# A change to a kernel

A Trainium2 kernel in Tile for eight cores. Each change is traced through the code before it is run; then its result is given, and at the end why.

## The inputs

From the reference program:

~~~python
kernel_name = 'mk_adaln_ffn_d1_seqx_r4_00b0e8'
~~~

The reference program's inputs, by name, type and shape, before any split over the cores:

~~~text
x: bfloat16 [32, 64, 1024]
cond_128: bfloat16 [32, 128]
fside_S_0: bfloat16 [64]
L0_cond_weight: bfloat16 [64, 16, 9]
L0_cond_c_weight: bfloat16 [64, 128]
L0_ffn_W: bfloat16 [1024, 1024]
L0_ffn_b: bfloat16 [1024]
L0_ffn_A: bfloat16 [4, 8, 1024]
L0_ffn_Bm: bfloat16 [4, 1024, 8]
L0_ffn_Wr: bfloat16 [4, 1024]
~~~

## The kernel

This version passes the check below.

~~~python
import numpy as np
import ml_dtypes
import concourse.bass as bass
from concourse import mybir
from concourse.libnrt import (
    PhysicalAddress,
    get_dma_mask_from_physical,
    logical_to_physical_core_id,
)
BF = mybir.dt.bfloat16
F32 = mybir.dt.float32
ACTF = mybir.ActivationFunctionType
ALU = mybir.AluOpType
AX = mybir.AxisListType
NS = 4
C = 64
L = 1024
LB = 1032
LT = 8
GROUPS = [list(range(8))]
def input_shard_spec():
    r = ("core_a", "core_b", "hbm")
    return {"x": (r, None, None), "cond_128": (r, None)}
def kernel(tc, ins, outs):
    nc = tc.nc
    x, cond, side = ins["x"], ins["cond_128"], ins["fside_S_0"]
    cw, ccw = ins["L0_cond_weight"], ins["L0_cond_c_weight"]
    W, b, A, Bm, Wr = (ins["L0_ffn_" + k] for k in ("W", "b", "A", "Bm", "Wr"))
    out = outs[0]
    consts = np.zeros((128, 132), dtype=np.float32)
    consts[:, :128] = np.eye(128)
    for p in range(64):
        consts[p, 128 + p // 16] = 1.0
    ctab = nc.inline_tensor(consts.astype(ml_dtypes.bfloat16), name="ctab")
    with tc.tile_pool(name="sb", bufs=1) as sb, \
            tc.tile_pool(name="ps", bufs=1, space=bass.MemoryType.PSUM) as ps:
        cst = sb.tile([128, 132], BF, name="cst")
        wn = sb.tile([64, 144], BF, name="wn")
        xs = sb.tile([128, NS, LB], BF, name="xs")
        xn = sb.tile([128, 2, L], BF, name="xn")
        sm = sb.tile([128, 128], BF, name="sm")
        srow = sb.tile([1, 64], BF, name="srow")
        ga_n = sb.tile([36, L], BF, name="ga_n")
        b_n = sb.tile([128, 4, 8, 8], BF, name="b_n")
        bt = sb.tile([33, L], BF, name="bt")
        wnat = [sb.tile([128, L], BF, name=f"wnat{i}") for i in range(8)]
        nc.vector.memset(xs[0:64, :, 0:4], 0.0)
        nc.vector.memset(xs[0:64, :, 1028:1032], 0.0)
        nc.vector.memset(xs[64:128, :, 0:3], 0.0)
        nc.vector.memset(xs[64:128, :, 1027:1032], 0.0)
        nc.sync.dma_start(out=wn[:], in_=cw.rearrange("o c k -> o (c k)"))
        nc.scalar.dma_start(out=cst[:], in_=ctab[:, :])
        for n in range(NS):
            nc.sync.dma_start(out=xs[0:64, n, 4:1028], in_=x[n])
            nc.scalar.dma_start(out=xs[64:128, n, 3:1027], in_=x[n])
        nc.gpsimd.dma_start(out=sm[0:64, :], in_=ccw[:, :])
        nc.gpsimd.dma_start(out=sm[64:68, :], in_=cond[:, :])
        nc.gpsimd.dma_start(out=srow[:], in_=side.rearrange("(a c) -> a c", a=1))
        nc.gpsimd.dma_start(out=ga_n[0:32, :], in_=A.rearrange("e r i -> (e r) i"))
        nc.gpsimd.dma_start(out=ga_n[32:36, :], in_=Wr[:, :])
        for i in range(8):
            nc.sync.dma_start(out=wnat[i][:], in_=W[i * 128:(i + 1) * 128, :])
        nc.gpsimd.dma_start(out=b_n[:], in_=Bm.rearrange("e (p j) r -> p e j r", j=8))
        nc.gpsimd.dma_start(out=bt[32:33, :], in_=b.rearrange("(a c) -> a c", a=1))
        nc.gpsimd.dma_start(
            out=xn[:], in_=x.rearrange("(t n) c l -> (n c) t l", t=2))
        ident = cst[:, 0:128]
        wexp = sb.tile([64, 10, 4, 16], BF, name="wexp")
        wk = sb.tile([128, 5, 64], BF, name="wk")
        nc.vector.memset(wexp[:, 9], 0.0)
        wv = wn[:].rearrange("o (c k) -> o k c", k=9)
        mk32 = sb.tile([64, 4], F32, name="mk32")
        nc.vector.tensor_copy(mk32[:], cst[0:64, 128:132])
        for g in range(4):
            nc.vector.tensor_scalar(
                out=wexp[:, 0:9, g, :], in0=wv, scalar1=mk32[:, g:g + 1],
                scalar2=None, op0=ALU.mult)
        pw = ps.tile([128, 5, 64], BF, name="pw", tag="pt", bufs=3)
        for m in range(5):
            nc.tensor.transpose(
                pw[:, m, :],
                wexp[:, 2 * m:2 * m + 2].rearrange("o s g c -> o (s g c)"),
                cst[0:64, 0:64])
        nc.vector.tensor_copy(wk[:], pw[:])
        smT = sb.tile([128, 68], BF, name="smT")
        pm = ps.tile([128, 68], BF, name="pm", tag="pt", bufs=3)
        nc.tensor.transpose(pm[:], sm[0:68, :], cst[0:68, 0:68])
        nc.vector.tensor_copy(smT[:], pm[:])
        condb = sb.tile([128, NS, 128], BF, name="condb")
        nc.vector.tensor_copy(
            condb[:], smT[:, 64:68].unsqueeze(2).to_broadcast([128, NS, 128]))
        ones = sb.tile([1, 128], BF, name="ones")
        nc.vector.memset(ones[:], 1.0)
        pb = ps.tile([128, NS, 64], F32, name="pb", tag="pc", bufs=2)
        for n in range(NS):
            nc.tensor.matmul(pb[:, n, :], condb[:, n, :], smT[:, 0:64], start=True, stop=False)
            nc.tensor.matmul(pb[:, n, :], ones[:], srow[:], start=False, stop=True)
        beta = sb.tile([128, NS, 64], F32, name="beta")
        nc.vector.tensor_copy(beta[:], pb[:])
        yT = sb.tile([128, LT, NS, 64], BF, name="yT")
        for lp in range(LT // 2):
            pc = ps.tile([128, 2, NS, 64], F32, name="pc", tag="pc", bufs=2)
            for j in range(2):
                lt = 2 * lp + j
                for n in range(NS):
                    for m in range(5):
                        nc.tensor.matmul(
                            pc[:, j, n, :],
                            xs[:, n, lt * 128 + 2 * m:lt * 128 + 2 * m + 128],
                            wk[:, m, :], start=(m == 0), stop=(m == 4))
                nc.vector.tensor_tensor(
                    out=yT[:, lt], in0=pc[:, j], in1=beta[:], op=ALU.add)
        gaT = sb.tile([128, LT, 36], BF, name="gaT")
        pg = ps.tile([128, LT, 36], BF, name="pg", tag="pt", bufs=3)
        for lt in range(LT):
            nc.tensor.transpose(pg[:, lt, :], ga_n[:, lt * 128:(lt + 1) * 128], cst[0:36, 0:36])
        nc.vector.tensor_copy(gaT[:], pg[:])
        b_p = sb.tile([128, 8, 4, 8], BF, name="b_p")
        nc.vector.tensor_copy(b_p[:], b_n[:].rearrange("p e j r -> p j e r"))
        pbt = ps.tile([32, 8, 128], BF, name="pbt", tag="pt", bufs=3)
        for j in range(8):
            nc.tensor.transpose(
                pbt[:, j, :], b_p[:, j].rearrange("p e r -> p (e r)"), ident)
        nc.scalar.copy(
            bt[0:32, :].rearrange("k (p j) -> k j p", j=8), pbt[:])
        WT = sb.tile([128, LT, 8, 128], BF, name="WT")
        def wtrans(ot):
            pt = ps.tile([128, LT, 128], BF, name="ptw", tag="pt", bufs=3)
            for lt in range(LT):
                nc.tensor.transpose(pt[:, lt, :], wnat[ot][:, lt * 128:(lt + 1) * 128], ident)
            nc.scalar.copy(WT[:, :, ot, :], pt[:])
        wtrans(0)
        wtrans(1)
        pgt = ps.tile([128, 2, 36], F32, name="pgt", tag="pc", bufs=2)
        for t in range(2):
            for lt in range(LT):
                nc.tensor.matmul(
                    pgt[:, t, :],
                    yT[:, lt, 2 * t:2 * t + 2, :].rearrange("p n c -> p (n c)"),
                    gaT[:, lt, :], start=(lt == 0), stop=(lt == LT - 1))
        gs = sb.tile([128, 2, 36], F32, name="gs")
        nc.vector.tensor_copy(gs[:], pgt[:])
        mx = sb.tile([128, 2, 1], F32, name="mx")
        nc.vector.tensor_reduce(out=mx[:], in_=gs[:, :, 32:36], axis=AX.X, op=ALU.max)
        dl = sb.tile([128, 2, 4], F32, name="dl")
        nc.vector.tensor_tensor(
            out=dl[:], in0=gs[:, :, 32:36], in1=mx[:].to_broadcast([128, 2, 4]),
            op=ALU.subtract)
        ex = sb.tile([128, 2, 4], F32, name="ex")
        nc.scalar.activation(ex[:], dl[:], ACTF.Exp)
        sme = sb.tile([128, 2, 1], F32, name="sme")
        nc.vector.tensor_reduce(out=sme[:], in_=ex[:], axis=AX.X, op=ALU.add)
        rs = sb.tile([128, 2, 1], F32, name="rs")
        nc.vector.reciprocal(rs[:], sme[:])
        gt = sb.tile([128, 2, 4], F32, name="gt")
        nc.vector.scalar_tensor_tensor(
            out=gt[:], in0=ex[:], scalar=2.0, in1=rs[:].to_broadcast([128, 2, 4]),
            op0=ALU.mult, op1=ALU.mult)
        pr = sb.tile([128, 2, 4, 8], BF, name="pr")
        nc.vector.tensor_tensor(
            out=pr[:], in0=gs[:, :, 0:32].rearrange("p t (e r) -> p t e r", e=4),
            in1=gt[:].unsqueeze(3).to_broadcast([128, 2, 4, 8]), op=ALU.mult)
        prT = sb.tile([33, 2, 128], BF, name="prT")
        nc.vector.memset(prT[32:33], 1.0)
        ppt = ps.tile([32, 2, 128], BF, name="ppt", tag="pt", bufs=3)
        for t in range(2):
            nc.tensor.transpose(ppt[:, t, :], pr[:, t].rearrange("p e r -> p (e r)"), ident)
        nc.vector.tensor_copy(prT[0:32], ppt[:])
        osb = [[sb.tile([128, 512], BF, name=f"osb{h}{t}") for t in range(2)] for h in range(2)]
        recv = [[sb.tile([128, 8, 512], BF, name=f"rv{h}{t}") for t in range(2)] for h in range(2)]
        for h in range(2):
            for ot in range(4 * h, 4 * h + 4):
                if ot >= 2:
                    wtrans(ot)
            for t in range(2):
                po = ps.tile([128, 512], F32, name="po", tag="po", bufs=3)
                for lt in range(LT):
                    nc.tensor.matmul(
                        po[:], yT[:, lt, 2 * t:2 * t + 2, :].rearrange("p n c -> p (n c)"),
                        WT[:, lt, 4 * h:4 * h + 4, :].rearrange("p a c -> p (a c)"),
                        start=(lt == 0), stop=False)
                nc.tensor.matmul(
                    po[:], prT[:, t, :], bt[:, h * 512:(h + 1) * 512], start=False, stop=True)
                nc.vector.tensor_tensor(
                    out=osb[h][t][:], in0=po[:], in1=xn[:, t, h * 512:(h + 1) * 512], op=ALU.add)
        ov = out.rearrange("(r t n) c l -> (n c) r t l", t=2, n=2)
        flat = [(h, t) for h in range(2) for t in range(2)]
        with tc.collective(
            replica_groups=GROUPS, sems=4,
            shared_outs=[recv[h][t][:] for h, t in flat],
        ) as cc:
            for arm in tc.SwitchCoreId([mybir.EngineType.Pool, mybir.EngineType.SP], n=256):
                rank = arm.logical % 8
                if rank == 0:
                    cc.wait_entry_barrier(synchronizes=[])
                    for k, (h, t) in enumerate(flat):
                        cc.wait_inc(cc.sems[k], 80, acquire=[recv[h][t][:]])
                    for k, (h, t) in enumerate(flat):
                        nc.sync.dma_start(
                            out=ov[:, 0, t, h * 512:(h + 1) * 512], in_=osb[h][t][:])
                        nc.sync.dma_start(
                            out=ov[:, 1:8, t, h * 512:(h + 1) * 512], in_=recv[h][t][:, 1:8, :])
                    continue
                dst = logical_to_physical_core_id(
                    arm.logical - rank, arm.node_id_4, trn_type="TRN2")
                pa = PhysicalAddress.from_phys(dst)
                full = get_dma_mask_from_physical(arm.pa.phys, dst)
                for k, (h, t) in enumerate(flat):
                    cc.remote_dma(
                        recv[h][t][:, rank, :], osb[h][t][:], remote_sem=cc.sems[k],
                        pid=pa.pnc, routing_id=pa.rid, dma_engine_mask=full)
~~~

## The check

Each version is built for the chip and then run in the instruction-level simulator with its race detector on. The run must end, and the outputs must be finite and agree with the reference within bounds. A version can fail by a data race, a semaphore race, a deadlock, NaN or inf, wrong values, a read of memory that it has not written, or a refusal by the build. The simulator fills memory that was never written with NaN and refuses most reads of bytes that still belong to an earlier tile. Tile gives a tile its slot at its first write; tiles of one tag take their slots in the order in which the code first writes them, while other ready work may be reordered; a deadlock over slots is found when the kernel is built. The race detector takes semaphore waits and drains, with what follows from them, as order. Queue order serves between TensorE's matmuls and transposes, except in the row-tile case below; on another engine it does not order a compute instruction's write after an earlier compute instruction's read, whatever the distance. It also counts as data races, when nothing orders them, two engines on one PSUM bank and 32-partition quadrant, reads included; two matmuls from different row tiles of one tiling mode into one bank and quadrant; and two Pool instructions in which different Q7 cores both read or both write the same 16 partitions, the cores being counted from each operand's start partition. A wait on an engine's compute instruction covers its earlier compute instructions. Most reads of SBUF or PSUM bytes last written under another tensor's name are refused, padding included.

## Change 1, to the kernel above

~~~diff
--- before.py
+++ after.py
@@ -12,200 +12,286 @@
 ACTF = mybir.ActivationFunctionType
 ALU = mybir.AluOpType
 AX = mybir.AxisListType
-NS = 4
-C = 64
+POOL = mybir.EngineType.Pool
+SP = mybir.EngineType.SP
 L = 1024
 LB = 1032
-LT = 8
 GROUPS = [list(range(8))]
+NARM = 256
+CW = 256
 def input_shard_spec():
-    r = ("core_a", "core_b", "hbm")
-    return {"x": (r, None, None), "cond_128": (r, None)}
+    pair = ("core_a", "core_b")
+    every = ("core_a", "core_b", "hbm")
+    return {
+        "x": (pair, None, None),
+        "cond_128": (every, None),
+        "L0_ffn_W": ("hbm", None),
+        "L0_ffn_b": ("hbm",),
+        "L0_ffn_Bm": (None, "hbm", None),
+    }
+def route(arm, rank):
+    dst = logical_to_physical_core_id(
+        arm.logical - arm.logical % 8 + rank, arm.node_id_4, trn_type="TRN2")
+    pa = PhysicalAddress.from_phys(dst)
+    return dict(pid=pa.pnc, routing_id=pa.rid,
+                dma_engine_mask=get_dma_mask_from_physical(arm.pa.phys, dst))
 def kernel(tc, ins, outs):
     nc = tc.nc
     x, cond, side = ins["x"], ins["cond_128"], ins["fside_S_0"]
     cw, ccw = ins["L0_cond_weight"], ins["L0_cond_c_weight"]
     W, b, A, Bm, Wr = (ins["L0_ffn_" + k] for k in ("W", "b", "A", "Bm", "Wr"))
     out = outs[0]
-    consts = np.zeros((128, 132), dtype=np.float32)
+    consts = np.zeros((128, 164), dtype=np.float32)
     consts[:, :128] = np.eye(128)
     for p in range(64):
         consts[p, 128 + p // 16] = 1.0
+        consts[p, 132 + p % 32] = 1.0
     ctab = nc.inline_tensor(consts.astype(ml_dtypes.bfloat16), name="ctab")
     with tc.tile_pool(name="sb", bufs=1) as sb, \
             tc.tile_pool(name="ps", bufs=1, space=bass.MemoryType.PSUM) as ps:
-        cst = sb.tile([128, 132], BF, name="cst")
+        cst = sb.tile([128, 164], BF, name="cst")
         wn = sb.tile([64, 144], BF, name="wn")
-        xs = sb.tile([128, NS, LB], BF, name="xs")
-        xn = sb.tile([128, 2, L], BF, name="xn")
+        xs = [sb.tile([128, 2, LB], BF, name=f"xs{t}") for t in range(2)]
+        xr = [sb.tile([128, 2, 512], BF, name=f"xr{s}") for s in range(2)]
         sm = sb.tile([128, 128], BF, name="sm")
         srow = sb.tile([1, 64], BF, name="srow")
         ga_n = sb.tile([36, L], BF, name="ga_n")
-        b_n = sb.tile([128, 4, 8, 8], BF, name="b_n")
-        bt = sb.tile([33, L], BF, name="bt")
-        wnat = [sb.tile([128, L], BF, name=f"wnat{i}") for i in range(8)]
-        nc.vector.memset(xs[0:64, :, 0:4], 0.0)
-        nc.vector.memset(xs[0:64, :, 1028:1032], 0.0)
-        nc.vector.memset(xs[64:128, :, 0:3], 0.0)
-        nc.vector.memset(xs[64:128, :, 1027:1032], 0.0)
-        nc.sync.dma_start(out=wn[:], in_=cw.rearrange("o c k -> o (c k)"))
+        b_n = sb.tile([128, 4, 4, 8], BF, name="b_n")
+        bt = sb.tile([33, 512], BF, name="bt")
+        wnat = [sb.tile([128, 2, L], BF, name=f"wnat{i}") for i in range(2)]
+        wz = sb.tile([128, 512], BF, name="wz")
+        nc.vector.memset(wz[:], 0.0)
+        for t in range(2):
+            nc.vector.memset(xs[t][:, :, 0:4], 0.0)
+            nc.vector.memset(xs[t][:, :, 1027:1032], 0.0)
+        nc.scalar.preload_act_table(ACTF.Exp)
+        nc.scalar.dma_start(out=wn[:], in_=cw.rearrange("o c k -> o (c k)"))
         nc.scalar.dma_start(out=cst[:], in_=ctab[:, :])
-        for n in range(NS):
-            nc.sync.dma_start(out=xs[0:64, n, 4:1028], in_=x[n])
-            nc.scalar.dma_start(out=xs[64:128, n, 3:1027], in_=x[n])
+        for arm in tc.SwitchCoreId([POOL, SP], n=NARM):
+            h = arm.logical % 2
+            def load_x(eng, t, gp, s):
+                q = gp * 64 + s * 32
+                n0 = 4 * h + 2 * t
+                eng.dma_start(
+                    out=xs[t][q:q + 32, :, 4 - s:1028 - s],
+                    in_=x[n0:n0 + 2, gp * 32:gp * 32 + 32, :].rearrange("n c l -> c n l"))
+            def load_w(i):
+                nc.sync.dma_start(
+                    out=wnat[i][:],
+                    in_=W[i * 256:(i + 1) * 256, :].rearrange("(a p) l -> p a l", p=128))
+            load_x(nc.sync, 0, 0, 0)
+            load_x(nc.gpsimd, 0, 1, 0)
+            load_x(nc.sync, 0, 0, 1)
+            load_x(nc.gpsimd, 0, 1, 1)
+            load_w(0)
+            load_x(nc.sync, 1, 0, 0)
+            load_x(nc.gpsimd, 1, 1, 0)
+            load_x(nc.sync, 1, 0, 1)
+            load_x(nc.gpsimd, 1, 1, 1)
+            load_w(1)
+            for s in range(2):
+                g = h ^ s
+                nc.sync.dma_start(
+                    out=xr[s][:],
+                    in_=x[4 * g:4 * g + 4, :, h * 512:(h + 1) * 512]
+                    .rearrange("(t n) c l -> (n c) t l", t=2))
         nc.gpsimd.dma_start(out=sm[0:64, :], in_=ccw[:, :])
         nc.gpsimd.dma_start(out=sm[64:68, :], in_=cond[:, :])
         nc.gpsimd.dma_start(out=srow[:], in_=side.rearrange("(a c) -> a c", a=1))
         nc.gpsimd.dma_start(out=ga_n[0:32, :], in_=A.rearrange("e r i -> (e r) i"))
         nc.gpsimd.dma_start(out=ga_n[32:36, :], in_=Wr[:, :])
-        for i in range(8):
-            nc.sync.dma_start(out=wnat[i][:], in_=W[i * 128:(i + 1) * 128, :])
-        nc.gpsimd.dma_start(out=b_n[:], in_=Bm.rearrange("e (p j) r -> p e j r", j=8))
+        nc.gpsimd.dma_start(out=b_n[:], in_=Bm.rearrange("e (p j) r -> p e j r", j=4))
         nc.gpsimd.dma_start(out=bt[32:33, :], in_=b.rearrange("(a c) -> a c", a=1))
-        nc.gpsimd.dma_start(
-            out=xn[:], in_=x.rearrange("(t n) c l -> (n c) t l", t=2))
         ident = cst[:, 0:128]
-        wexp = sb.tile([64, 10, 4, 16], BF, name="wexp")
-        wk = sb.tile([128, 5, 64], BF, name="wk")
-        nc.vector.memset(wexp[:, 9], 0.0)
+        pwarm = ps.tile([128, 512], F32, name="pwarm", tag="po", bufs=2)
+        for i in range(7):
+            nc.tensor.matmul(pwarm[:], wz[:, 0:128], wz[:], start=True, stop=True)
+        wexp = sb.tile([64, 2, 11, 32], BF, name="wexp")
+        mk32 = sb.tile([64, 4], F32, name="mk32")
+        nc.vector.memset(wexp[:, :, 0], 0.0)
+        nc.vector.memset(wexp[:, :, 10], 0.0)
+        nc.vector.tensor_copy(mk32[:], cst[0:64, 128:132])
         wv = wn[:].rearrange("o (c k) -> o k c", k=9)
-        mk32 = sb.tile([64, 4], F32, name="mk32")
-        nc.vector.tensor_copy(mk32[:], cst[0:64, 128:132])
         for g in range(4):
-            nc.vector.tensor_scalar(
-                out=wexp[:, 0:9, g, :], in0=wv, scalar1=mk32[:, g:g + 1],
-                scalar2=None, op0=ALU.mult)
-        pw = ps.tile([128, 5, 64], BF, name="pw", tag="pt", bufs=3)
-        for m in range(5):
-            nc.tensor.transpose(
-                pw[:, m, :],
-                wexp[:, 2 * m:2 * m + 2].rearrange("o s g c -> o (s g c)"),
-                cst[0:64, 0:64])
-        nc.vector.tensor_copy(wk[:], pw[:])
+            dst = wexp[:, g // 2, 1:10, (g % 2) * 16:(g % 2) * 16 + 16]
+            if g % 2 == 0:
+                nc.vector.tensor_scalar(
+                    out=dst, in0=wv, scalar1=mk32[:, g:g + 1], scalar2=None, op0=ALU.mult)
+            else:
+                nc.scalar.activation(dst, wv, ACTF.Copy, scale=mk32[:, g:g + 1])
+        pw = ps.tile([128, 10, 32], F32, name="pw", tag="pt", bufs=2)
+        for gp in range(2):
+            for d in range(10):
+                nc.tensor.matmul(
+                    pw[gp * 64:gp * 64 + 64, d, :],
+                    wexp[:, gp, d:d + 2, :].rearrange("o s c -> o (s c)"),
+                    cst[0:64, 132:164], start=True, stop=True)
+        t2 = sb.tile([128, 6, 4, 32], BF, name="t2")
+        for r in range(4):
+            m0 = r // 2
+            d0 = 1 - r % 2
+            src = pw[:, d0:d0 + 9:2, :]
+            if r % 2 == 0:
+                nc.vector.tensor_copy(t2[:, m0:m0 + 5, r, :], src)
+            else:
+                nc.scalar.copy(t2[:, m0:m0 + 5, r, :], src)
         smT = sb.tile([128, 68], BF, name="smT")
-        pm = ps.tile([128, 68], BF, name="pm", tag="pt", bufs=3)
+        pm = ps.tile([128, 68], BF, name="pm", tag="pt", bufs=2)
         nc.tensor.transpose(pm[:], sm[0:68, :], cst[0:68, 0:68])
         nc.vector.tensor_copy(smT[:], pm[:])
-        condb = sb.tile([128, NS, 128], BF, name="condb")
+        condb = sb.tile([128, 4, 128], BF, name="condb")
         nc.vector.tensor_copy(
-            condb[:], smT[:, 64:68].unsqueeze(2).to_broadcast([128, NS, 128]))
+            condb[:], smT[:, 64:68].unsqueeze(2).to_broadcast([128, 4, 128]))
         ones = sb.tile([1, 128], BF, name="ones")
         nc.vector.memset(ones[:], 1.0)
-        pb = ps.tile([128, NS, 64], F32, name="pb", tag="pc", bufs=2)
-        for n in range(NS):
+        pb = ps.tile([128, 4, 64], F32, name="pb", tag="pt", bufs=2)
+        for n in range(4):
             nc.tensor.matmul(pb[:, n, :], condb[:, n, :], smT[:, 0:64], start=True, stop=False)
             nc.tensor.matmul(pb[:, n, :], ones[:], srow[:], start=False, stop=True)
-        beta = sb.tile([128, NS, 64], F32, name="beta")
-        nc.vector.tensor_copy(beta[:], pb[:])
-        yT = sb.tile([128, LT, NS, 64], BF, name="yT")
-        for lp in range(LT // 2):
-            pc = ps.tile([128, 2, NS, 64], F32, name="pc", tag="pc", bufs=2)
-            for j in range(2):
-                lt = 2 * lp + j
-                for n in range(NS):
-                    for m in range(5):
-                        nc.tensor.matmul(
-                            pc[:, j, n, :],
-                            xs[:, n, lt * 128 + 2 * m:lt * 128 + 2 * m + 128],
-                            wk[:, m, :], start=(m == 0), stop=(m == 4))
-                nc.vector.tensor_tensor(
-                    out=yT[:, lt], in0=pc[:, j], in1=beta[:], op=ALU.add)
-        gaT = sb.tile([128, LT, 36], BF, name="gaT")
-        pg = ps.tile([128, LT, 36], BF, name="pg", tag="pt", bufs=3)
-        for lt in range(LT):
-            nc.tensor.transpose(pg[:, lt, :], ga_n[:, lt * 128:(lt + 1) * 128], cst[0:36, 0:36])
-        nc.vector.tensor_copy(gaT[:], pg[:])
-        b_p = sb.tile([128, 8, 4, 8], BF, name="b_p")
-        nc.vector.tensor_copy(b_p[:], b_n[:].rearrange("p e j r -> p j e r"))
-        pbt = ps.tile([32, 8, 128], BF, name="pbt", tag="pt", bufs=3)
-        for j in range(8):
-            nc.tensor.transpose(
-                pbt[:, j, :], b_p[:, j].rearrange("p e r -> p (e r)"), ident)
-        nc.scalar.copy(
-            bt[0:32, :].rearrange("k (p j) -> k j p", j=8), pbt[:])
-        WT = sb.tile([128, LT, 8, 128], BF, name="WT")
+        beta = sb.tile([128, 4, 2, 32], F32, name="beta")
+        nc.vector.tensor_copy(beta[:].rearrange("p n g c -> p n (g c)"), pb[:])
+        yT = [sb.tile([128, 8, 2, 2, 32], BF, name=f"yT{t}") for t in range(2)]
+        yS = [sb.tile([128, 8, 128], BF, name=f"yS{t}") for t in range(2)]
+        prT = [sb.tile([33, 128], BF, name=f"prT{t}") for t in range(2)]
+        prS = [sb.tile([33, 128], BF, name=f"prS{t}") for t in range(2)]
+        for t in range(2):
+            nc.vector.memset(prT[t][32:33], 1.0)
+            nc.vector.memset(prS[t][32:33], 1.0)
+        gaT = sb.tile([128, 8, 36], BF, name="gaT")
+        WT = sb.tile([128, 8, 4, 128], BF, name="WT")
+        NCH = 512 // CW
+        recv = [sb.tile([128, 8, CW], BF, name=f"rv{k}") for k in range(4 * NCH)]
+        def conv(t):
+            for hh in range(2):
+                pc = [ps.tile([128, 4, 2, 32], F32, name=f"pc{gp}", tag=f"pc{gp}", bufs=2)
+                      for gp in range(2)]
+                for n in range(2):
+                    for m in (1, 2, 3, 4, 0, 5):
+                        for gp in range(2):
+                            r0, r1 = (0, 2) if m == 0 else (2, 4) if m == 5 else (0, 4)
+                            o = 512 * hh + 2 * m
+                            nc.tensor.matmul(
+                                pc[gp][:, r0:r1, n, :],
+                                xs[t][gp * 64:gp * 64 + 64, n, o:o + 509:4],
+                                t2[gp * 64:gp * 64 + 64, m, r0:r1, :],
+                                start=(m == 1), stop=(m == 5), skip_group_check=True)
+                for gp in range(2):
+                    nc.vector.tensor_tensor(
+                        out=yT[t][:, 4 * hh:4 * hh + 4, :, gp, :], in0=pc[gp][:],
+                        in1=beta[:, 2 * t:2 * t + 2, gp, :].unsqueeze(1)
+                        .to_broadcast([128, 4, 2, 32]),
+                        op=ALU.add)
+        def pos(kt):
+            o = 512 * (kt // 4) + kt % 4
+            return slice(o, o + 509, 4)
         def wtrans(ot):
-            pt = ps.tile([128, LT, 128], BF, name="ptw", tag="pt", bufs=3)
-            for lt in range(LT):
-                nc.tensor.transpose(pt[:, lt, :], wnat[ot][:, lt * 128:(lt + 1) * 128], ident)
+            pt = ps.tile([128, 8, 128], BF, name="ptw", tag="pt", bufs=2)
+            for kt in range(8):
+                nc.tensor.transpose(pt[:, kt, :], wnat[ot // 2][:, ot % 2, pos(kt)], ident)
             nc.scalar.copy(WT[:, :, ot, :], pt[:])
-        wtrans(0)
-        wtrans(1)
-        pgt = ps.tile([128, 2, 36], F32, name="pgt", tag="pc", bufs=2)
-        for t in range(2):
-            for lt in range(LT):
+        def lora_weights():
+            pg = ps.tile([128, 8, 36], BF, name="pg", tag="pt", bufs=2)
+            for kt in range(8):
+                nc.tensor.transpose(pg[:, kt, :], ga_n[:, pos(kt)], cst[0:36, 0:36])
+            nc.vector.tensor_copy(gaT[:], pg[:])
+            b_p = sb.tile([128, 4, 4, 8], BF, name="b_p")
+            nc.gpsimd.tensor_copy(b_p[:], b_n[:].rearrange("p e j r -> p j e r"))
+            pbt = ps.tile([32, 4, 128], BF, name="pbt", tag="pt", bufs=2)
+            for j in range(4):
+                nc.tensor.transpose(
+                    pbt[:, j, :], b_p[:, j].rearrange("p e r -> p (e r)"), ident)
+            nc.scalar.copy(bt[0:32, :].rearrange("k (p j) -> k j p", j=4), pbt[:])
+        def ycol(t, kt):
+            return yT[t][:, kt].rearrange("p n g c -> p (n g c)")
+        def gates(t):
+            pg = ps.tile([128, 36], F32, name="pgt", tag="pt", bufs=2)
+            for kt in range(8):
+                nc.tensor.matmul(pg[:], ycol(t, kt), gaT[:, kt, :], start=(kt == 0), stop=(kt == 7))
+            gs = sb.tile([128, 36], F32, name=f"gs{t}")
+            nc.vector.tensor_copy(gs[:], pg[:])
+            nmx = sb.tile([128, 1], F32, name=f"nmx{t}")
+            nc.vector.tensor_reduce(out=nmx[:], in_=gs[:, 32:36], axis=AX.X, op=ALU.max, negate=True)
+            ex = sb.tile([128, 4], F32, name=f"ex{t}")
+            sme = sb.tile([128, 1], F32, name=f"sme{t}")
+            nc.scalar.activation(ex[:], gs[:, 32:36], ACTF.Exp, bias=nmx[:], accum_out=sme[:])
+            rs = sb.tile([128, 1], F32, name=f"rs{t}")
+            nc.vector.reciprocal(rs[:], sme[:])
+            gt = sb.tile([128, 4], F32, name=f"gt{t}")
+            nc.vector.tensor_scalar(
+                out=gt[:], in0=ex[:], scalar1=rs[:], scalar2=2.0, op0=ALU.mult, op1=ALU.mult)
+            pr = sb.tile([128, 4, 8], BF, name=f"pr{t}")
+            nc.vector.tensor_tensor(
+                out=pr[:], in0=gs[:, 0:32].rearrange("p (e r) -> p e r", e=4),
+                in1=gt[:].unsqueeze(2).to_broadcast([128, 4, 8]), op=ALU.mult)
+            ppt = ps.tile([32, 128], BF, name="ppt", tag="pt", bufs=2)
+            nc.tensor.transpose(ppt[:], pr[:].rearrange("p e r -> p (e r)"), ident)
+            nc.vector.tensor_copy(prT[t][0:32], ppt[:])
+        def ffn(k):
+            tl, c = divmod(k, NCH)
+            t, s = tl // 2, tl % 2
+            po = ps.tile([128, CW], F32, name="po", tag="po", bufs=2)
+            q = CW // 128
+            for kt in range(8):
                 nc.tensor.matmul(
-                    pgt[:, t, :],
-                    yT[:, lt, 2 * t:2 * t + 2, :].rearrange("p n c -> p (n c)"),
-                    gaT[:, lt, :], start=(lt == 0), stop=(lt == LT - 1))
-        gs = sb.tile([128, 2, 36], F32, name="gs")
-        nc.vector.tensor_copy(gs[:], pgt[:])
-        mx = sb.tile([128, 2, 1], F32, name="mx")
-        nc.vector.tensor_reduce(out=mx[:], in_=gs[:, :, 32:36], axis=AX.X, op=ALU.max)
-        dl = sb.tile([128, 2, 4], F32, name="dl")
-        nc.vector.tensor_tensor(
-            out=dl[:], in0=gs[:, :, 32:36], in1=mx[:].to_broadcast([128, 2, 4]),
-            op=ALU.subtract)
-        ex = sb.tile([128, 2, 4], F32, name="ex")
-        nc.scalar.activation(ex[:], dl[:], ACTF.Exp)
-        sme = sb.tile([128, 2, 1], F32, name="sme")
-        nc.vector.tensor_reduce(out=sme[:], in_=ex[:], axis=AX.X, op=ALU.add)
-        rs = sb.tile([128, 2, 1], F32, name="rs")
-        nc.vector.reciprocal(rs[:], sme[:])
-        gt = sb.tile([128, 2, 4], F32, name="gt")
-        nc.vector.scalar_tensor_tensor(
-            out=gt[:], in0=ex[:], scalar=2.0, in1=rs[:].to_broadcast([128, 2, 4]),
-            op0=ALU.mult, op1=ALU.mult)
-        pr = sb.tile([128, 2, 4, 8], BF, name="pr")
-        nc.vector.tensor_tensor(
-            out=pr[:], in0=gs[:, :, 0:32].rearrange("p t (e r) -> p t e r", e=4),
-            in1=gt[:].unsqueeze(3).to_broadcast([128, 2, 4, 8]), op=ALU.mult)
-        prT = sb.tile([33, 2, 128], BF, name="prT")
-        nc.vector.memset(prT[32:33], 1.0)
-        ppt = ps.tile([32, 2, 128], BF, name="ppt", tag="pt", bufs=3)
-        for t in range(2):
-            nc.tensor.transpose(ppt[:, t, :], pr[:, t].rearrange("p e r -> p (e r)"), ident)
-        nc.vector.tensor_copy(prT[0:32], ppt[:])
-        osb = [[sb.tile([128, 512], BF, name=f"osb{h}{t}") for t in range(2)] for h in range(2)]
-        recv = [[sb.tile([128, 8, 512], BF, name=f"rv{h}{t}") for t in range(2)] for h in range(2)]
-        for h in range(2):
-            for ot in range(4 * h, 4 * h + 4):
-                if ot >= 2:
-                    wtrans(ot)
-            for t in range(2):
-                po = ps.tile([128, 512], F32, name="po", tag="po", bufs=3)
-                for lt in range(LT):
-                    nc.tensor.matmul(
-                        po[:], yT[:, lt, 2 * t:2 * t + 2, :].rearrange("p n c -> p (n c)"),
-                        WT[:, lt, 4 * h:4 * h + 4, :].rearrange("p a c -> p (a c)"),
-                        start=(lt == 0), stop=False)
-                nc.tensor.matmul(
-                    po[:], prT[:, t, :], bt[:, h * 512:(h + 1) * 512], start=False, stop=True)
-                nc.vector.tensor_tensor(
-                    out=osb[h][t][:], in0=po[:], in1=xn[:, t, h * 512:(h + 1) * 512], op=ALU.add)
-        ov = out.rearrange("(r t n) c l -> (n c) r t l", t=2, n=2)
-        flat = [(h, t) for h in range(2) for t in range(2)]
+                    po[:], yS[t][:, kt, :] if s else ycol(t, kt),
+                    WT[:, kt, c * q:(c + 1) * q, :].rearrange("p a c -> p (a c)"),
+                    start=(kt == 0), stop=False)
+            nc.tensor.matmul(
+                po[:], (prS if s else prT)[t][:], bt[:, c * CW:(c + 1) * CW],
+                start=False, stop=True)
+            nc.vector.tensor_tensor(
+                out=recv[k][:, 0, :], in0=po[:], in1=xr[s][:, t, c * CW:(c + 1) * CW], op=ALU.add)
+        ov = out.rearrange("(p g t n) c l -> (n c) p g t l", g=2, t=2, n=2)
         with tc.collective(
-            replica_groups=GROUPS, sems=4,
-            shared_outs=[recv[h][t][:] for h, t in flat],
+            replica_groups=GROUPS, sems=4 + 4 * NCH,
+            shared_outs=[t_[:] for t_ in (*yS, *prS, *recv)],
         ) as cc:
-            for arm in tc.SwitchCoreId([mybir.EngineType.Pool, mybir.EngineType.SP], n=256):
-                rank = arm.logical % 8
-                if rank == 0:
-                    cc.wait_entry_barrier(synchronizes=[])
-                    for k, (h, t) in enumerate(flat):
-                        cc.wait_inc(cc.sems[k], 80, acquire=[recv[h][t][:]])
-                    for k, (h, t) in enumerate(flat):
-                        nc.sync.dma_start(
-                            out=ov[:, 0, t, h * 512:(h + 1) * 512], in_=osb[h][t][:])
-                        nc.sync.dma_start(
-                            out=ov[:, 1:8, t, h * 512:(h + 1) * 512], in_=recv[h][t][:, 1:8, :])
-                    continue
-                dst = logical_to_physical_core_id(
-                    arm.logical - rank, arm.node_id_4, trn_type="TRN2")
-                pa = PhysicalAddress.from_phys(dst)
-                full = get_dma_mask_from_physical(arm.pa.phys, dst)
-                for k, (h, t) in enumerate(flat):
+            def swap(t):
+                for arm in tc.SwitchCoreId([POOL], n=NARM):
+                    to = route(arm, arm.logical % 8 ^ 1)
                     cc.remote_dma(
-                        recv[h][t][:, rank, :], osb[h][t][:], remote_sem=cc.sems[k],
-                        pid=pa.pnc, routing_id=pa.rid, dma_engine_mask=full)
+                        yS[t][:], yT[t][:].rearrange("p k n g c -> p k (n g c)"),
+                        remote_sem=cc.sems[2 * t], **to)
+                    cc.remote_dma(
+                        prS[t][0:32], prT[t][0:32], remote_sem=cc.sems[2 * t + 1], **to)
+                cc.wait_inc(cc.sems[2 * t], 16, acquire=[yS[t][:]])
+                cc.wait_inc(cc.sems[2 * t + 1], 16, acquire=[prS[t][:]])
+            def gather(ks):
+                for arm in tc.SwitchCoreId([POOL, SP], n=NARM):
+                    rank = arm.logical % 8
+                    if rank == 0:
+                        cc.wait_entry_barrier(synchronizes=[])
+                    for k in ks:
+                        tl, c = divmod(k, NCH)
+                        t, s = tl // 2, tl % 2
+                        sem = cc.sems[4 + k]
+                        if rank == 0:
+                            cc.wait_inc(sem, 80, acquire=[recv[k][:]])
+                            for h in range(2):
+                                o = h * 512 + c * CW
+                                nc.sync.dma_start(
+                                    out=ov[:, :, h ^ s, t, o:o + CW],
+                                    in_=recv[k][:, h:8:2, :])
+                        else:
+                            cc.remote_dma(
+                                recv[k][:, rank, :], recv[k][:, 0, :], remote_sem=sem,
+                                **route(arm, 0))
+            conv(0)
+            wtrans(0)
+            wtrans(1)
+            lora_weights()
+            gates(0)
+            swap(0)
+            own0 = list(range(NCH))
+            ffn(0)
+            wtrans(2)
+            wtrans(3)
+            ffn(1)
+            gather(own0)
+            conv(1)
+            gates(1)
+            swap(1)
+            rest = list(range(NCH, 4 * NCH))
+            for k in rest:
+                ffn(k)
+            gather(rest)
~~~

### Trace

1. Hunks in order.
- Shard spec: `x` goes to four shards, `W`, `b` and `Bm` are halved on "hbm". `route` is new.
- Tiles: `xs`, `xr`, `wnat`, `bt`, `b_n`, `wz` are reshaped or new. `cst` widens to 164.
- Loads move into a `SwitchCoreId([POOL, SP])`.
- `pwarm`, `wexp`, `pw` and `t2` replace the weight setup. Tags: pt 2, po 2, pc0 2, pc1 2.
- `conv`, `pos`, `wtrans`, `lora_weights`, `gates`, `ffn` replace the straight code.
- `swap` and `gather` use 12 semaphores. `recv[k]` slot 0 replaces `osb`.

2. PSUM space: 2+2+2+2 = 8 banks. `ptw` is 8·128·2 = 2048 B, `pw` 10·32·4 = 1280 B, `pc` 1024 B, `po` 1024 B. Each fits one bank. SBUF shrinks in `xs` and `wnat`; `recv` is 8·4096 = 32 KiB as before. The total stays far from the limit.

3. Does `wexp` give the right taps? Slots 1..9 hold k = slot−1; slots 0 and 10 are memset to zero. `pw[gp*64+s*32+c, d, j]` sums over o with o%32 = j and group mask, giving tap d+s−1. For r=0, d = 1,3,5,7,9 gives k = 2j+s; the last is slot 10, zero. For r=1, d = 0,2,..,8 gives 2j−1+s; the first is slot 0, zero. Both slices have five entries, matching `m0:m0+5`.

4. Does the conv need those taps? `xs` column c holds x[c−4] for s=0 and x[c−3] for s=1. With o = 512hh+2m and step 4, output position 512hh+4i+r needs k = 2m+s−r. For r=2, m=1+j gives 2j+s; for r=3, 2j−1+s. This agrees with step 3. The largest column is 512+10+508 = 1030, inside 1032.

5. Are unwritten parts of `t2` read? m=0 is written for r 0,1 only, m=5 for r 2,3 only. `(0, 2) if m == 0 else (2, 4) if m == 5` reads just those. Pads: memsets cover 0:4 and 1027:1032 in all rows. The DMAs then overwrite column 3 (s=1) and column 1027 (s=0), a tracked write after write on one tile.

6. Accumulation: `start=(m == 1)` comes first in the order and covers r 0:4. m=0 and m=5 add to set bits. For n=1 the new start clears the bank's bits after n=0 has ended at m=5, and the Trainium skill's page on PSUM says only bits are cleared, not data. The groups are sequential within each `pc[gp]`.

7. Row tiles: gp=0 uses rows 0–63, gp=1 rows 64–127, interleaved. Do they share a bank? `tag=f"pc{gp}"` separates the tiles, and two live tiles never share a bank; a slot of pc0 is only ever written by row tile 0. `pw` uses rows 0–63 for both halves, differing in column tile. No row-tile conflict follows.

8. `pw` is read by Vector (r even) and Scalar (r odd) from one bank. Would that be a bank conflict? Both reads are on one tile, and same-bank accesses of two engines within one tensor are serialized. The `wexp` halves written by two engines are disjoint SBUF columns.

9. `conv` write: `yT[t][:, 4*hh:4*hh+4, :, gp, :]` takes [128,4,2,32], with `beta` rows n = 2t, 2t+1 broadcast over r. kt = 4hh+r, and `pos(kt)` starts at 512(kt//4)+kt%4, the same permutation for W and A. Slice end: 512+3+509 = 1024. `ycol` orders (n g c), equal to n·64+channel, as in `xr`.

10. Half-size weights: 512 rows make two `wnat` of 2·128 rows. `WT` has ot 0..3. `ffn` chunk c uses two ot of 128 = CW. `bt` is 512 wide and `b_n` has j=4. For k=0..1 only t=0, s=0 is needed; k=2,3 use `yS[0]`; k=4,5 use `yT[1]`; k=6,7 use `yS[1]`. `wtrans(2)` and `wtrans(3)` precede `ffn(1)`, which uses ot 2,3.

11. Gates: `negate=True` makes nmx = −max, Exp(x+nmx) is the softmax numerator, and `accum_out` gives its sum. gt = ex·rs·2, as before. All are f32 SBUF operands of 128 partitions. `Copy` with a [64,1] f32 scale matches what the ScalarE page grants: scale may be a per-partition pointer.

12. Pool: `nc.gpsimd.tensor_copy(b_p...)` works SBUF to SBUF on one dtype and is the only Pool compute instruction. No PSUM operand and no Q7 pair arises.

13. Batch indexing: rank = 2p+h, if the shard order is the row-major one that the old `ov[:, r]` relied on. Own batches within the pair shard are 4h..4h+3, and `cond` remains at four rows. `xr[s]` takes g = h^s. The output goes to `ov[:, :, h ^ s, t, o:o+CW]` from `recv[k][:, h:8:2, :]`: four ranks, p = 0..3. This is consistent.

14. Semaphore counts: the old code waits for 80 from seven senders, so the senders do not each add 16. Three senders at 16 plus four at 8 gives 48+32 = 80, fitting three on one die and four on the other. The gather still has seven senders by the same masks to rank 0, so 80 stands. The partner `rank ^ 1` shares an HBM and so a die, giving 16 under that reading, as `wait_inc(..., 16)` expects. Indices run 0..3 and 4..11 of 12, each with one purpose, so no shared-semaphore race appears.

15. Deadlock: both partners send in `swap(0)` before waiting. Rank 0 then waits for chunks 0 and 1, which need only each sender's own t=0 data and its own sends of `swap(0)` ahead of them. `swap(1)` follows on every core. No cycle. Pool slots: pt goes pw, pm, pb, ptw, ptw, pg, pbt, pgt, ppt, ptw, ptw, pgt, ppt; each is evacuated by a copy needing no later pt tile. `pwarm` has no reader, so it releases after its matmuls.

16. `recv[k][:, 0, :]` is written by Vector inside the collective. Could the remote writes collide? They land in slots 1..7, `recv[k][:, rank, :]`. On rank 0 the acquire of the whole tile follows `ffn(k)`, so the output DMA follows both. On other ranks no remote write lands in their `recv`. `prS` row 32 is memset locally, and the remote write covers 0:32 only.

17. Entry barrier: `swap` has no explicit wait, but neither did the old senders. Rank 0 now calls `wait_entry_barrier` in two gathers. Whether a repeated call is harmless is not printed.

18. Weighing: the mapping, taps, banks and counts all close. The riskiest new access is the partner's write into `yS`, closed by `cc.wait_inc(cc.sems[2 * t], 16, acquire=[yS[t][:]])`. The remaining doubt is unseen builder behaviour in steps 11 and 17. The forecast is a pass.

Verdict before the run: it passes the check (chance of passing: 69 in 100).

### Result

The version passed the check.

## Why change 1 passed

A near version read memory that it had not written, or went out of bounds:

~~~text
concourse.bass_interp.WorkerFailure: Worker process crashed during simulation: 1 (exit code 1), 2 (exit code 1), 3 (exit code 1), 4 (exit code 1), 5 (exit code 1), 6 (exit code 1), 7 (exit code 1), 8 (exit code 1)
Worker 1 raised RuntimeError: Attempt to read data for sbuf tensor WT_3277 (id: 36) accessed memory that's uninitialized
(The other workers' errors are in this exception's `raised`, and on stderr.)
~~~

From that version to this one:

~~~diff
--- before.py
+++ after.py
@@ -284,10 +284,10 @@
             swap(0)
             own0 = list(range(NCH))
-            for k in own0:
-                ffn(k)
+            ffn(0)
+            wtrans(2)
+            wtrans(3)
+            ffn(1)
             gather(own0)
             conv(1)
-            wtrans(2)
-            wtrans(3)
             gates(1)
             swap(1)
~~~

The easiest place to break was the order of `wtrans` against `ffn`. With `NCH = 512 // CW` = 2, `ffn(1)` has c = 1 and q = 2, so it reads `WT[:, kt, 2:4, :]`. Those bytes are written only by `nc.scalar.copy(WT[:, :, ot, :], pt[:])` for ot 2 and 3. In this version `wtrans(2)` and `wtrans(3)` stand between `ffn(0)` and `ffn(1)`, and `ffn(0)` needs only ot 0 and 1, which `wtrans(0)` and `wtrans(1)` supply.

The near version ran `for k in own0: ffn(k)` first and the two calls only after `conv(1)`. Tile draws dependencies from the order in which the code traces accesses, so a read traced before its write gets no wait on it. The message names the tensor: `WT_3277 ... uninitialized`. The message names no instruction, but only `ffn` reads `WT`, `ffn(0)` reads blocks 0 and 1, which are written, and every later chunk is traced after the two calls. The reader is therefore the `ffn(1)` matmul.

The rule is from the code (which ot each chunk reads) and the message (unwritten bytes refused).

The other risk, the partner's write into `yS`, is held by `cc.wait_inc(cc.sems[2 * t], 16, acquire=[yS[t][:]])`: later reads of `yS[t]` wait for that count, though the call itself holds no engine.

On a chip. No chip run of this version is shown, and a pass in the simulator leaves that open.

The trace in hindsight. The forecast was right. Step 10 decided it: "`wtrans(2)` and `wtrans(3)` precede `ffn(1)`, which uses ot 2,3". The closing step ranked the `yS` exchange as riskiest instead.

Step 2 is false in "SBUF shrinks in `xs` and `wnat`" as far as `xs` goes: two tiles of [128, 2, LB] take the same 8256 bytes per partition as the old [128, 4, LB]. `wnat` does shrink, from 16 KiB to 8 KiB, and the conclusion on space stands.

Step 15 is false in "Rank 0 then waits for chunks 0 and 1": `cc.wait_inc` only declares a count and holds no engine; the accesses of `recv[k]` traced after it wait.

Step 14's 16 and 8 per sender was a guess to fit 80; the pass confirms the declared totals, not that split. Step 17's doubt, two `wait_entry_barrier` calls on rank 0, is settled for the simulator. Step 13's shard order was an assumption that the agreeing outputs support.

To carry over. When a rewrite splits a weight into blocks transposed at different points, list which blocks each chunk's matmul reads and check that every one is written earlier in the traced code, here `WT` blocks 2 and 3 before `ffn(1)`.
